# A change to a kernel

A Trainium2 kernel in raw Bass. Each change is traced through the code before it is run; then its result is given, and at the end why.

## The inputs

From the reference program:

~~~python
kernel_name = 'mk_seq_preln_d1_jaxref_r8_c0f7f3'
~~~

The reference program's inputs, by name, type and shape:

~~~text
L0_attn_x: float32 [4, 512, 128]
L0_attn_W_rvk: float32 [384, 128]
L0_attn_W_out: float32 [128, 128]
L0_attn_time_decay: float32 [128]
L0_attn_time_first: float32 [128]
L0_ffn_Wqkv: float32 [6, 128, 3072]
L0_ffn_q_scale: float32 [6, 64]
L0_ffn_k_scale: float32 [6, 64]
L0_ffn_Wo: float32 [6, 1024, 128]
L0_ffn_ln_g: float32 [6, 128]
L0_ffn_ln_b: float32 [6, 128]
L0_ffn_W1: float32 [6, 128, 682]
L0_ffn_b1: float32 [6, 682]
L0_ffn_W2: float32 [6, 341, 128]
L0_ffn_b2: float32 [6, 128]
~~~

## The kernel

This version passes the check below. Parts that the changes do not touch are left out, as marked.

~~~python
from contextlib import ExitStack
import numpy as np
import concourse.bass as bass
from concourse import mybir
F32 = mybir.dt.float32
F32R = mybir.dt.float32r
BF16 = mybir.dt.bfloat16
I32 = mybir.dt.int32
ALU = mybir.AluOpType
ACT = mybir.ActivationFunctionType
AX = mybir.AxisListType
P = 128
BATCH, SEQ = 4, 512
DEPTH, HEADS, DH, WINDOW = 6, 16, 64, 32
INNER = HEADS * DH
NBLK = SEQ // P
NWIN = P // WINDOW
ITEMS = DEPTH * BATCH
BLOCKS = ITEMS * NBLK
# ... lines 20 to 27 left out
NHID = len(HID)
# ... lines 29 to 32 left out
def shape_constants():
# ... lines 34 to 40 left out
    power = (t - SEQ // 2) / np.float32(WINDOW // 2)
# ... lines 42 to 50 left out
    q = np.arange(P)[:, None] % WINDOW
    j = np.arange(2 * WINDOW)[None, :]
    own = np.where((j >= q) & (j <= q + WINDOW), 0.0, MASKED)
    first = np.where(j < WINDOW, MASKED, own)
# ... lines 55 to 60 left out
def need(eng, sem, value, most=None):
    value = value if most is None else min(value, most)
    if value > 0:
        eng.wait_ge(sem, value)
# ... lines 65 to 115 left out
def build(nc, x, w_rvk, w_out, time_decay, time_first, w_qkv, q_scale, k_scale, w_o, ln_g, ln_b,
          w_1, b_1, w_2, b_2, ident_in, center_in, rot_in, mask_in, out):
    x_res_dram = nc.dram_tensor("x_res_scratch", (P, BATCH, SEQ), F32, kind="Internal").ap()
    with ExitStack() as whole:
# ... lines 120 to 123 left out
        bank = [whole.enter_context(nc.psum_tensor(f"bank{i}", [P, 512], F32)) for i in range(6)]
        wide = whole.enter_context(nc.psum_tensor("wide", [P, 2, 512], F32))
# ... lines 126 to 143 left out
def time_mixing(nc, weights, w_qkv, bank, x, w_rvk, w_out, time_decay, time_first, q_scale, k_scale,
# ... lines 145 to 148 left out
    with ExitStack() as ctx:
# ... lines 150 to 268 left out
        def _(dve):
# ... lines 270 to 343 left out
            def residual(b):
                if not finished_here(b):
                    return
                p = b % 2
                dve.wait_ge(o_ready, b + 1)
                dve.wait_ge(xt_evac, 2 * b + 2)
                need(dve, stored[p], 16 * (b // 2))
                need(dve, cen_ready, b - 1)
                dve.tensor_tensor(x_res[:, p], bank[5][:], x_t[:, b], ALU.add).then_inc(res_ready, 1)
# ... lines 353 to 384 left out
            for b in range(BATCH):
                scan_state(b)
                residual(b - 1)
# ... lines 388 to 479 left out
        def _(pe):
            def turn_x(b):
# ... lines 482 to 485 left out
                for j in range(NBLK):
                    mm = pe.transpose(bank[0][:, j * P:(j + 1) * P], xn[:, b * NBLK + j, :], ident[:])
                mm.then_inc(xt_ready, 1)
                pe.wait_ge(loaded_x[b], 16)
                need(pe, xt_evac, 2 * b)
                for j in range(NBLK):
                    mm = pe.transpose(bank[1][:, j * P:(j + 1) * P], x_nat[:, b * NBLK + j, :], ident[:])
                mm.then_inc(xt_ready, 1)
# ... lines 494 to 503 left out
            def centre(b):
# ... lines 505 to 512 left out
                for j in range(NBLK):
                    mm = pe.matmul(bank[7][:, j:j + 1], xsq[:, p, j * P:(j + 1) * P], mean_col[:], start=True, stop=True)
                mm.then_inc(st_ready, 1)
# ... lines 516 to 521 left out
            def widen(b):
# ... lines 523 to 525 left out
                for j in range(NBLK):
                    mm = pe.transpose(bank[7][:, j * P:(j + 1) * P],
                                      rstd2[:, b % 2, j:j + 1].to_broadcast([P, P]), ident[:])
                mm.then_inc(bc_ready, 1)
            pe.wait_ge(loaded_w, 32)
            for j in range(3):
                mm = pe.transpose(bank[7][:, j * P:(j + 1) * P], w_rvk_nat[:, j, :], ident[:])
            mm.then_inc(w_t_ready, 1)
# ... lines 534 to 550 left out
def transformer(nc, bank, wide, weights, w_qkv, q_scale, k_scale, w_o, w_1, w_2, ident, center, mean_col, x_state, vecs, qk_rows,
# ... lines 552 to 556 left out
    STEPS = BLOCKS + TAIL_STEPS
    PAD = WINDOW
    NORMS = QK_CHUNKS * HPC
    N_CONST = 9
    HELD = ITEMS - 2
    SINES = 3
    FIRST_SPLIT = 3 * NBLK
    with ExitStack() as ctx:
# ... lines 565 to 600 left out
        projected, qk_turned, scored, p_turned = sems("projected", 6), sems("qk_turned", 4), sem("scored"), sems("p_turned", 2)
# ... lines 602 to 609 left out
        v_taken, squared, qk_taken = sems("v_taken", 2), sems("squared", 4), sems("qk_taken", 4)
        exp_done, p_taken, o_taken = sems("exp_done", 2), sems("p_taken", 2), sems("o_taken", 2)
        xs_copied, xs2_ready, cen_taken = sem("xs_copied"), sem("xs2_ready"), sem("cen_taken")
        xn_ready, gelu_done = sem("xn_ready"), sem("gelu_done")
        added, normed, xs_ready = sems("added", 4), sems("normed", 4), sem("xs_ready")
        raw_used, tables_ready = weights.raw_used, weights.tables_ready
        def live(g):
            return 0 <= g < BLOCKS
        def real(item):
            return 0 <= item < ITEMS
        def layer_of(item):
            return item // BATCH
        def last(item):
            return ITEMS - BATCH <= item < ITEMS
        def batch_slot(item):
            return x_state[:, item % BATCH, :]
        def gate_bank(m, j):
            if m == HELD:
                return bank[1]
            return bank[(6, 1, 3)[j]] if m == ITEMS - 1 else bank[5]
        def up_bank(m, j):
            if m == HELD:
                return bank[0]
            return bank[(4, 0, 2)[j]] if m == ITEMS - 1 else bank[4]
        def gated_of(m, j):
            if m == HELD and j > 0:
                return probs[:, 0, j - 1, :]
# ... lines 637 to 642 stand in the diff
            return g + 1 if live(g) else BLOCKS + 1
        def bank_of(c):
            return bank[c % 2]
        block = ctx.enter_context(nc.Block())
        @block.sync
        def _(sp):
            def move_v(g):
                if not live(g):
                    return
                item, t = divmod(g, NBLK)
                sp.wait_ge(v_taken[0], g + 1)
                sp.wait_ge(v_taken[1], g + 1)
                sp.dma_start(v[PAD:P, t, 0, :, :], v[0:P - PAD, t, 1, :, :]).then_inc(v_moved[t], 16)
                if t > 0:
                    sp.dma_start(v[0:PAD, t, 0, :, :], v[P - PAD:P, t - 1, 1, :, :]).then_inc(v_moved[t], 16)
            def load_w_o(layer):
                need(sp, wo_done, BATCH * NBLK * (layer - 1))
                sp.dma_start(w_o_s[:, layer % 2, :, :], w_o[layer].rearrange("(p r) n -> r p n", r=P)).then_inc(w_o_loaded, 16)
            def load_w_1(layer):
                sp.wait_ge(raw_used, W_CHUNKS * (layer + 1))
                sp.dma_start(weights.raw[:].rearrange("p a c -> p (a c)")[:, 0:2 * DIM_INNER], w_1[layer]).then_inc(w_1_loaded, 16)
            def load_w_2(layer):
                need(sp, y_ready, BATCH * layer)
                sp.dma_start(w_2_s[:, 0:2, :], w_2[layer, 0:2 * P].rearrange("(j r) n -> r j n", r=P)).then_inc(w_2_loaded, 16)
                sp.dma_start(w_2_s[0:HID[2], 2, :], w_2[layer, 2 * P:]).then_inc(w_2_loaded, 16)
# ... lines 668 to 684 left out
            def behind_scores(step):
                need(sp, scored, 2 * (step - 1), 2 * BLOCKS)
# ... lines 687 to 723 left out
        def _(pool):
# ... lines 725 to 736 left out
            def normalise(g, c):
                if not live(g):
                    return
                pool.wait_ge(rooted, g + 1)
                pool.wait_ge(added[c], g + 1)
                view = qk[:, g % 2, c, :].rearrange("p (h d) -> p h d", d=DH)
                pool.tensor_tensor(view, view, rnorm[:, g % 2, c * HPC:(c + 1) * HPC].unsqueeze(2)
                                   .to_broadcast([P, HPC, DH]), ALU.mult).then_inc(normed[c], 1)
# ... lines 745 to 758 left out
            for step in range(STEPS):
# ... lines 760 to 783 left out
                normalise(step - 1, 3)
# ... lines 785 to 787 left out
                normalise(step - 1, 0)
# ... lines 789 to 795 left out
                normalise(step - 1, 2)
# ... lines 797 to 805 left out
                normalise(step - 1, 1)
# ... lines 807 to 817 left out
        def _(dve):
# ... lines 819 to 881 left out
            def maximum(g, r):
                if not live(g):
                    return
                dve.wait_ge(scored, 2 * (g + 1))
                dve.tensor_reduce(row_max[:, r, :], bank[4 + r][:].rearrange("p (s k) -> p s k", k=2 * WINDOW),
                                  AX.X, ALU.max).then_inc(maxed[r], 1)
            def shift(g, r):
                if not live(g):
                    return
                dve.wait_ge(maxed[r], g + 1)
                need(dve, p_turned[r], g - 1)
                dve.tensor_tensor(probs[:, g % 2, r, :].rearrange("p (s k) -> p s k", k=2 * WINDOW),
                                  bank[4 + r][:].rearrange("p (s k) -> p s k", k=2 * WINDOW),
                                  row_max[:, r, :].unsqueeze(2).to_broadcast([P, HPC, 2 * WINDOW]),
                                  ALU.subtract).then_inc(shifted[r], 1)
            def normalise(g, m):
                if not live(g):
                    return
                sums = wide[:, :, 0:4 * (DH + 1)].rearrange("p w (s d) -> p w s d", d=DH + 1)
                dve.wait_ge(weighed[m], 2 * (g + 1))
                dve.reciprocal(row_sum[:, m, :, :].unsqueeze(3), sums[:, :, :, DH:DH + 1]).then_inc(inverted[m], 1)
                dve.wait_ge(inverted[m], g + 1)
                need(dve, o_turned[m], g)
                dve.tensor_tensor(o[:, m, :, :, :], sums[:, :, :, 0:DH],
                                  row_sum[:, m, :, :].unsqueeze(3).to_broadcast([P, 2, 4, DH]),
                                  ALU.mult).then_inc(o_normed[m], 1)
            def residual(g):
                if not live(g):
                    return
                item, t = divmod(g, NBLK)
                cols = slice(P * t, P * (t + 1))
                dve.wait_ge(wo_done, g + 1)
                dve.tensor_tensor(x1[:, item % 2, cols], bank[4][:, 0:P], batch_slot(item)[:, cols],
                                  ALU.add).then_inc(x1_done, 1)
# ... lines 916 to 933 left out
                dve.wait_ge(rstd_wide, m + 1)
                dve.wait_ge(cen_taken, 2 * (m + 1))
                need(dve, up_ready, NHID * m)
                dve.scalar_tensor_tensor(xn[:], xc[:], vecs[:, LN_G, layer_of(m):layer_of(m) + 1], bank[4][:],
                                         ALU.mult, ALU.mult).then_inc(xn_scaled, 1)
            def gate(m, j):
                if not real(m):
                    return
                n = HID[j]
                dve.wait_ge(gelu_done, NHID * m + j + 1)
                dve.wait_ge(up_ready, NHID * m + j + 1)
                need(dve, y_ready, m)
                dve.scalar_tensor_tensor(hidden[0:n, j, :], up_bank(m, j)[0:n, :],
                                         vecs[0:n, B1_UP + j, layer_of(m):layer_of(m) + 1],
                                         gated_of(m, j)[0:n, :], ALU.add, ALU.mult).then_inc(hidden_ready, 1)
            def finish_item(m):
                if not real(m):
                    return
                dve.wait_ge(y_ready, m + 1)
                dve.wait_ge(x1_done, NBLK * (m + 1))
                if last(m):
                    dve.wait_ge(x1_full, m % BATCH + 1)
                dve.scalar_tensor_tensor(batch_slot(m), bank[5][:], vecs[:, B2, layer_of(m):layer_of(m) + 1],
                                         x1[:, m % 2, :], ALU.add, ALU.add).then_inc(x2_done, 1)
# ... lines 958 to 963 stand in the diff
                rotate(step, 0)
                if step == BLOCKS + 4:
                    gate(HELD, 2)
                if t == 0:
                    scale_xn(item - 2)
                if step == BLOCKS + 4:
                    finish_item(HELD)
# ... lines 971 to 978 stand in the diff
                if step == 1:
                    late_state()
                maximum(step - 2, 0)
                maximum(step - 2, 1)
                shift(step - 2, 0)
                sum_squares(step, 0)
                shift(step - 2, 1)
                rotate(step, 2)
                residual(step - 3)
                sum_squares(step, 1)
                rotate(step, 3)
                if t == 0 and not held:
                    gate(item - 2, 0)
                if step == BLOCKS + 3:
                    gate(HELD, 1)
                if t == 3:
                    take_var(item - 1)
                sum_squares(step, 2)
                if t == 1 and not held:
                    finish_item(item - 2)
                sum_squares(step, 3)
                if step == 0:
                    late_var()
                normalise(step - 2, 0)
        @block.scalar
        def _(act):
# ... lines 1005 to 1020 left out
            def take_v(g, n):
# ... lines 1022 to 1029 left out
                act.copy(v[:, t, 1, n * HPC:(n + 1) * HPC, 0:DH],
                         bank_of(c)[:].rearrange("p (h d) -> p h d", d=DH)).then_inc(v_taken[n], 1)
# ... lines 1032 to 1036 left out
                act.activation(squares[:, c % 2, :], bank_of(Q0 + c)[:], ACT.Square).then_inc(squared[c], 1)
            def take_qk(g, c):
                if not live(g):
                    return
                t = g % NBLK
                act.wait_ge(qk_turned[c], g + 1)
                need(act, scored, 2 * g)
                pairs = slice(4 * (c % 2), 4 * (c % 2) + 4)
                dst = q_t[:, pairs, :] if c < 2 else k_t[:, pairs, PAD + P * t:PAD + P * (t + 1)]
                act.copy(dst, bank[2 + c % 2][:].rearrange("p (h d) -> p h d", d=P)).then_inc(qk_taken[c], 1)
            def exponentiate(g, r):
                if not live(g):
                    return
                act.wait_ge(shifted[r], g + 1)
                act.activation(probs[:, g % 2, r, :], probs[:, g % 2, r, :], ACT.Exp, scale=QK_SCALE).then_inc(exp_done[r], 1)
            def take_probs(g, r):
                if not live(g):
                    return
                act.wait_ge(p_turned[r], g + 1)
                need(act, weighed[1], 2 * g)
                act.copy(p_t[:, r, :, :], bank[2 + r][:].rearrange("p (s q) -> p s q", q=P)).then_inc(p_taken[r], 1)
            def take_o(g, m):
                if not live(g):
                    return
                act.wait_ge(o_turned[m], g + 1)
# ... lines 1062 to 1068 stand in the diff
                act.wait_ge(x1_done, NBLK * (m + 1))
                need(act, centred, m)
                act.copy(xs2[0:half, :], x1[0:half, m % 2, :]).then_inc(xs2_ready, 1)
                act.copy(xs2[half:P, 1:SEQ], x1[half:P, m % 2, 0:SEQ - 1]).then_inc(xs2_ready, 1)
            def take_centred(m):
                if not real(m):
                    return
                act.wait_ge(centred, m + 1)
                need(act, hidden_ready, NHID * m if m < ITEMS - 1 else NHID * HELD + 1)
                if m < ITEMS - 1:
                    need(act, up_ready, NHID * m)
                else:
                    act.wait_ge(xn_ready, m)
                act.activation(xsq[:], bank[5][:], ACT.Square).then_inc(cen_taken, 1)
                act.copy(xc[:], bank[5][:]).then_inc(cen_taken, 1)
            def late_centred():
                act.wait_ge(late.cen_ready, BATCH)
                act.activation(late.xsq, bank[6][:], ACT.Square).then_inc(late.cen_evac, 1)
                act.copy(late.xc, bank[6][:]).then_inc(late.cen_evac, 1)
            def bias_xn(m):
                if not real(m):
                    return
                act.wait_ge(xn_scaled, m + 1)
                bias = vecs[:, LN_B, layer_of(m):layer_of(m) + 1]
                act.activation(xn_hi[:], xn[:], ACT.Identity, bias=bias).then_inc(xn_copied, 1)
                act.wait_ge(xn_copied, 2 * m + 1)
                act.activation(xn[:], xn[:], ACT.Identity, bias=bias).then_inc(xn_copied, 1)
            def gelu(m, j):
                if not real(m):
                    return
                n = HID[j]
                act.wait_ge(gate_ready, NHID * m + j + 1)
                if j == 0:
                    act.wait_ge(var_done, m + 1)
                need(act, hidden_ready, NHID * m + j - (m == ITEMS - 1 and j > 0))
                if m == HELD and j > 0:
                    act.wait_ge(p_turned[j - 1], BLOCKS)
                act.activation(gated_of(m, j)[0:n, :], gate_bank(m, j)[0:n, :], ACT.Gelu,
                               bias=vecs[0:n, B1_GATE + j, layer_of(m):layer_of(m) + 1]).then_inc(gelu_done, 1)
            def take_out(m):
                if not last(m):
                    return
                b = m % BATCH
                act.wait_ge(out_turned, b + 1)
                if b < BATCH - 1:
                    need(act, out_stored, 16 * b)
                else:
                    act.wait_ge(summed[2], BLOCKS)
                act.copy(o_nat_of(b).rearrange("p j c -> p (j c)"), out_bank(m)[:]).then_inc(out_taken, 1)
            act.wait_ge(constants_ready, N_CONST)
            shift_tokens(0, 0)
            shift_tokens(0, 1)
# ... lines 1121 to 1126 stand in the diff
                    shift_tokens(item + 1, 0)
                if t == 3:
                    shift_tail(item - 1)
                if step == BLOCKS + 3:
                    gelu(HELD, 1)
                take_v(step, 0)
                take_qk(step - 2, 0)
                if t == 1 and not held:
                    gelu(item - 2, 2)
                if step == BLOCKS + 5:
                    take_out(HELD)
                take_qk(step - 2, 1)
                if t == 0:
                    bias_xn(item - 2)
                if t == 3:
                    take_centred(item - 1)
                if step == BLOCKS + 3:
                    gelu(HELD, 2)
                square(step, 0)
                take_o(step - 3, 0)
                square(step, 1)
                if step == 0:
                    late_centred()
                take_o(step - 3, 1)
                exponentiate(step - 2, 0)
                take_qk(step - 1, 3)
                exponentiate(step - 2, 1)
                if t == 0 and item > 0:
                    shift_tokens(item, 1)
                square(step, 2)
                take_probs(step - 2, 0)
                take_probs(step - 2, 1)
                if t == 2 and not held:
# ... lines 1160 to 1167 stand in the diff
        @block.tensor
        def _(pe):
            def lean(step, t):
                return 3 * NBLK <= step < BLOCKS and step % NBLK == t
            def project(g, c):
                if not live(g):
                    return
                item, t = divmod(g, NBLK)
                if t == 0:
                    pe.wait_ge(raw_used, W_CHUNKS * layer_of(item) + c + 1)
                if t % 2 == 0 and c == 0:
                    pe.wait_ge(xs_ready, 2 * item + t // 2 + 1)
                    if g == 0:
                        pe.wait_ge(constants_ready, N_CONST)
                if c == V0:
                    need(pe, squared[3], g)
                if c == Q0:
                    need(pe, v_taken[1], g)
                if c == Q1:
                    pe.wait_ge(v_taken[0], g + 1)
                if c >= K0:
                    pe.wait_ge(squared[c - 2 - Q0], g + 1)
                l_hi, l_lo = xs_hi[:, P * t:P * (t + 1)], xs_lo[:, P * t:P * (t + 1)]
                n = weights.slot(layer_of(item), c)
# ... lines 1192 to 1199 left out
            def late_variance():
                pe.wait_ge(late.cen_evac, 2 * BATCH - 1)
                for j in range(NBLK):
                    mm = pe.matmul(bank[7][:, j:j + 1], late.xsq[:, j * P:(j + 1) * P], mean_col[:], start=True, stop=True)
                mm.then_inc(late.st_ready, 1)
            def late_widen():
                pe.wait_ge(late.seeded, BATCH)
                pe.wait_ge(rooted, 1)
                for j in range(NBLK):
                    mm = pe.transpose(bank[7][:, j * P:(j + 1) * P],
                                      rnorm[:, 0, NORMS + j:NORMS + j + 1].to_broadcast([P, P]), ident[:])
                mm.then_inc(late.bc_ready, 1)
            def turn_qk(g, c, before, value):
                if not live(g):
                    return
                pe.wait_ge(normed[c], g + 1)
                if not (c == Q1 - Q0 and lean(g + 1, 2)):
                    need(pe, before, value)
                for j in range(4):
                    mm = pe.transpose(bank[2 + c % 2][:, j * P:(j + 1) * P],
                                      qk[:, g % 2, c, j * P:(j + 1) * P], ident[:])
                mm.then_inc(qk_turned[c], 1)
# ... lines 1222 to 1229 left out
            def score(g, step):
                if not live(g):
                    return
                item, t = divmod(step, NBLK)
                if not lean(step, 3):
                    for c in range(QK_CHUNKS):
                        pe.wait_ge(qk_taken[c], g + 1)
                    need(pe, x1_done, g - 1)
                    need(pe, shifted[0], g)
                    need(pe, shifted[1], g)
                if t == 0:
                    need(pe, xn_scaled, item - 1, ITEMS)
                if t == 1:
                    need(pe, hidden_ready, NHID * (item - 1), NHID * HELD)
                if t == 2:
                    need(pe, x2_done, item - 1, ITEMS)
                if t == 3:
                    need(pe, cen_taken, 2 * item, 2 * ITEMS)
                if t == 0:
                    need(pe, var_taken, item - 1, ITEMS)
                for h in range(4):
                    for r in range(2):
                        row = slice(DH * r, DH * (r + 1))
                        cuts = mask_cuts(step, 2 * h + r)
                        for part, cols in enumerate(map(slice, cuts, cuts[1:])):
                            pe.matmul(bank[4 + r][WINDOW * h:WINDOW * (h + 1), cols], ident_bf[row, DH * r:DH * r + WINDOW],
                                      mask_bf[row, min(g % NBLK, 1), cols], start=(part == 0), stop=True,
                                      skip_group_check=(part > 0))
                tok = P * (g % NBLK)
                for s in range(2):
                    for place in range(NWIN):
                        w = 2 * (place % 2) + place // 2
                        col = (NWIN * s + place) * 2 * WINDOW
                        for h in range(4):
                            pair = 4 * s + h
                            for r in range(2):
                                row = slice(DH * r, DH * (r + 1))
                                mm = pe.matmul(bank[4 + r][WINDOW * h:WINDOW * (h + 1), col:col + 2 * WINDOW],
                                               q_t[row, pair, WINDOW * w:WINDOW * (w + 1)],
                                               k_t[row, pair, tok + WINDOW * w:tok + WINDOW * w + 2 * WINDOW],
                                               start=False, stop=True, skip_group_check=True)
                                if s == 1 and place == NWIN - 1 and h == 3:
                                    mm.then_inc(scored, 1)
            def turn_probs(g, r):
                if not live(g):
                    return
                pe.wait_ge(exp_done[r], g + 1)
                if r == 0:
                    if not lean(g + 2, 2):
                        need(pe, o_taken[0], g)
# ... lines 1280 to 1286 stand in the diff
            def weigh(g, m):
                if not live(g):
                    return
                item, t = divmod(g, NBLK)
                if m == 0:
                    pe.wait_ge(p_taken[1], g + 1)
                    pe.wait_ge(v_moved[t], (16 if t == 0 else 32) * (item + 1))
                    if not lean(g + 2, 2):
                        pe.wait_ge(p_taken[0], g + 1)
                        need(pe, o_normed[1], g)
                    if g == 0:
                        pe.wait_ge(late.xl_ready, BATCH)
                else:
                    pe.wait_ge(o_normed[0], g + 1)
                for s in range(2):
                    for r in range(2):
                        quad = 2 * s + r
                        for h in range(4):
                            for w in range(2):
                                row = slice(2 * WINDOW * w, 2 * WINDOW * (w + 1))
                                mm = pe.matmul(wide[WINDOW * h:WINDOW * (h + 1), w, quad * (DH + 1):(quad + 1) * (DH + 1)],
                                               p_t[row, r, 2 * s + m, WINDOW * h:WINDOW * (h + 1)],
                                               v[row, t, m, 8 * s + 2 * h + r, :], start=True, stop=True)
                                if quad == 3 and h == 3:
                                    mm.then_inc(weighed[m], 1)
            def turn_o(g, m):
                if not live(g):
# ... lines 1314 to 1326 stand in the diff
                if not live(g):
                    return
                layer = layer_of(g // NBLK)
                if not lean(g + 3, 2):
                    pe.wait_ge(w_o_loaded, 16 * (layer + 1))
                    pe.wait_ge(o_taken[0], g + 1)
                    pe.wait_ge(o_taken[1], g + 1)
                    need(pe, x1_done, g)
                need(pe, shifted[0], g + 2, BLOCKS)
                for p in range(PAIRS):
                    mm = pe.matmul(bank[4][:, 0:P], w_o_s[:, layer % 2, p, :], o_t[:, g % 2, p, :],
                                   start=(p == 0), stop=(p == PAIRS - 1))
                mm.then_inc(wo_done, 1)
            def centre(m):
                if not real(m):
                    return
                pe.wait_ge(xs2_ready, 2 * (m + 1))
                if not lean(NBLK * (m + 1) + 3, 3):
                    need(pe, shifted[1], NBLK * (m + 1) + 1, BLOCKS)
                    need(pe, x2_done, m, HELD)
                need(pe, out_taken, m - (ITEMS - BATCH), BATCH - 2)
                pe.matmul(bank[5][:], center[:], xs2[:], start=True, stop=True).then_inc(centred, 1)
            def variance(m):
                if not real(m):
                    return
                pe.wait_ge(cen_taken, 2 * (m + 1))
                need(pe, x1_done, NBLK * (m + 1) + 1, BLOCKS)
                for j in range(NBLK):
                    mm = pe.matmul(bank[4][:, j:j + 1], xsq[:, j * P:(j + 1) * P], mean_col[:], start=True, stop=True)
                mm.then_inc(var_done, 1)
            def widen_rstd(m):
# ... lines 1358 to 1361 left out
                for j in range(NBLK):
                    mm = pe.transpose(bank[4][:, j * P:(j + 1) * P],
                                      rnorm[:, g % 2, NORMS + j:NORMS + j + 1].to_broadcast([P, P]), ident[:])
                mm.then_inc(rstd_wide, 1)
            def expand(m, j):
                if not real(m):
                    return
                if j == 0:
                    pe.wait_ge(w_1_split, 4 * (layer_of(m) + 1))
                    pe.wait_ge(xn_copied, 2 * m + 1)
                    if m == HELD:
                        pe.wait_ge(v_taken[1], BLOCKS)
                        pe.wait_ge(squared[3], BLOCKS)
                    elif m == ITEMS - 1:
                        pe.wait_ge(o_normed[1], BLOCKS)
                        pe.wait_ge(x1_done, BLOCKS)
                    else:
                        need(pe, shifted[1], NBLK * (m + 2) - 1, BLOCKS)
                        need(pe, x1_done, NBLK * (m + 2) - 2, BLOCKS)
                elif m < ITEMS - 1:
                    pe.wait_ge(hidden_ready, NHID * m + j)
                elif j == 1:
                    pe.wait_ge(hidden_ready, NHID * m)
                else:
                    pe.wait_ge(o_taken[0], BLOCKS)
                    pe.wait_ge(o_taken[1], BLOCKS)
                sides = ((gate_bank(m, j), NHID + j, gate_ready), (up_bank(m, j), j, up_ready))
                def from_hi(dst, tile):
                    pe.matmul(dst[:], w_1_hi[:, tile, :], xn_hi[:], start=True, stop=False)
                    pe.matmul(dst[:], w_1_lo[:, tile, :], xn_hi[:], start=False, stop=False)
                def from_lo(dst, tile, signal):
                    pe.matmul(dst[:], w_1_hi[:, tile, :], xn_lo[:], start=False, stop=True).then_inc(signal, 1)
                if j == 0:
                    for dst, tile, signal in sides:
                        from_hi(dst, tile)
                    pe.wait_ge(xn_ready, m + 1)
                    for dst, tile, signal in sides:
                        from_lo(dst, tile, signal)
                else:
                    for dst, tile, signal in sides:
                        from_hi(dst, tile)
                        from_lo(dst, tile, signal)
            def contract(m):
                if not real(m):
                    return
                pe.wait_ge(w_2_loaded, 32 * (layer_of(m) + 1))
                if m < ITEMS - 1:
                    pe.wait_ge(hidden_ready, NHID * (m + 1))
                if m >= HELD:
                    pe.wait_ge(cen_taken, 2 * ITEMS)
                    need(pe, x2_done, m, HELD + 1)
                need(pe, shifted[1], NBLK * (m + 2), BLOCKS)
                for j in range(NHID):
                    n = HID[j]
                    if m == ITEMS - 1:
                        pe.wait_ge(hidden_ready, NHID * m + j + 1)
                    mm = pe.matmul(bank[5][:], w_2_s[0:n, j, :], hidden[0:n, j, :], start=(j == 0), stop=(j == NHID - 1))
                mm.then_inc(y_ready, 1)
            def keep_busy(n):
                for _ in range(n):
                    pe.matmul(wide[:, 1, :], ident_bf[:], mask_bf[:, 1, :], start=True, stop=True)
            def turn_out(m):
                if not last(m):
                    return
                pe.wait_ge(x2_done, m + 1)
                need(pe, shifted[1], NBLK * (m + 2) + 1, BLOCKS)
                for j in range(NBLK):
                    mm = pe.transpose(out_bank(m)[:, j * P:(j + 1) * P], batch_slot(m)[:, j * P:(j + 1) * P], ident[:])
                mm.then_inc(out_turned, 1)
# ... lines 1431 to 1436 stand in the diff
                if t == 1 and not held:
                    expand(item - 2, 2)
                if t == 3:
                    centre(item - 1)
                if step == 0:
                    late_output()
                weigh(step - 3, 1)
                if step == BLOCKS + 4:
                    expand(HELD, 2)
                if t == 0:
                    widen_rstd(item - 2)
                if step == BLOCKS + 4:
# ... lines 1449 to 1456 stand in the diff
                project(step, K1)
                if step == 0:
                    late_variance()
                if step == 1:
# ... lines 1461 to 1468 stand in the diff
                    contract(item - 2)
                turn_probs(step - 2, 0)
                turn_probs(step - 2, 1)
                if t == 0 and not held:
                    expand(item - 2, 0)
                if t == 2 and not held:
                    turn_out(item - 2)
                if step == BLOCKS + 3:
                    keep_busy(4)
                if t == 3:
                    variance(item - 1)
                project(step, V1)
# ... lines 1481 to 1488 stand in the diff
        "L0_ffn_Wqkv", "L0_ffn_q_scale", "L0_ffn_k_scale", "L0_ffn_Wo", "L0_ffn_ln_g", "L0_ffn_ln_b",
        "L0_ffn_W1", "L0_ffn_b1", "L0_ffn_W2", "L0_ffn_b2"]
def kernel(**inputs):
    import numpy as _np
    import concourse.bacc as _bacc
    from concourse import mybir as _mybir
    from concourse.bass_utils import run_bass_kernel_spmd as _run
    nc = _bacc.Bacc("TRN2", target_bir_lowering=False, num_devices=1)
    arrays, args = {}, []
    for name in _INS:
        arrays[f"in_{name}"] = _np.ascontiguousarray(inputs[name])
    for name, a in shape_constants().items():
        arrays[f"const_{name}"] = a
    for name, a in arrays.items():
        args.append(nc.dram_tensor(name, a.shape, _mybir.dt.from_np(a.dtype), kind="ExternalInput").ap())
    args.append(nc.dram_tensor("out_0", (BATCH, SEQ, P), F32, kind="ExternalOutput").ap())
    build(nc, *args)
    r = _run(nc, [arrays], core_ids=[0])
    return r.results[0]["out_0"]
~~~

## The check

Each version is built for the chip and then run in the instruction-level simulator with its race detector on. The run must end, and the outputs must be finite and agree with the reference within bounds. A version can fail by a data race, a semaphore race, a deadlock, NaN or inf, wrong values, a read of memory that it has not written, or a refusal by the build. The simulator fills memory that was never written with NaN and refuses most reads of bytes that still belong to an earlier tile.

## Change 1, to the kernel above

~~~diff
--- before.py
+++ after.py
@@ -637,6 +637,8 @@
             return xs2 if m == ITEMS - 1 and j == 1 else gated
         def out_bank(m):
             return bank[7] if m == HELD else bank[5]
+        def o_bank(g, m):
+            return bank[1] if g == BLOCKS - 2 and m == 1 else bank[2 + m]
         def o_nat_of(b):
             return squares[:, 0, :].rearrange("p (j c) -> p j c", c=P) if b == BATCH - 1 else o_nat
         def root_count(g):
@@ -958,6 +960,20 @@
             for step in range(STEPS):
                 item, t = divmod(step, NBLK)
                 held = item - 2 == HELD
+                if step == BLOCKS + 1:
+                    maximum(BLOCKS - 1, 0)
+                    maximum(BLOCKS - 1, 1)
+                    shift(BLOCKS - 1, 0)
+                    shift(BLOCKS - 1, 1)
+                    normalise(BLOCKS - 2, 1)
+                    normalise(BLOCKS - 1, 0)
+                    residual(BLOCKS - 2)
+                    continue
+                if step == BLOCKS + 2:
+                    normalise(BLOCKS - 1, 1)
+                    gate(HELD, 0)
+                    residual(BLOCKS - 1)
+                    continue
                 if t == 1 and not held:
                     gate(item - 2, 1)
                 root(step - 1)
@@ -971,8 +987,6 @@
                 if t == 1 and not held:
                     gate(item - 2, 2)
                 normalise(step - 3, 1)
-                if step == BLOCKS + 2:
-                    gate(HELD, 0)
                 rotate(step, 1)
                 if step == 0:
                     late_residual()
@@ -1062,7 +1076,7 @@
                 need(act, wo_done, g - 1)
                 dst = o_t[:, g % 2, :, :].rearrange("p a (w m q) -> p w m a q", w=2, q=WINDOW)
                 act.copy(dst[:, :, m, :, :],
-                         bank[2 + m][:].rearrange("p (w a q) -> p w a q", w=2, q=WINDOW)).then_inc(o_taken[m], 1)
+                         o_bank(g, m)[:].rearrange("p (w a q) -> p w a q", w=2, q=WINDOW)).then_inc(o_taken[m], 1)
             def shift_tail(m):
                 if not real(m):
                     return
@@ -1121,6 +1135,21 @@
             for step in range(STEPS):
                 item, t = divmod(step, NBLK)
                 held = item - 2 == HELD
+                if step == BLOCKS + 1:
+                    take_qk(BLOCKS - 1, 0)
+                    take_qk(BLOCKS - 1, 1)
+                    take_o(BLOCKS - 2, 0)
+                    exponentiate(BLOCKS - 1, 0)
+                    exponentiate(BLOCKS - 1, 1)
+                    take_probs(BLOCKS - 1, 0)
+                    take_probs(BLOCKS - 1, 1)
+                    take_o(BLOCKS - 2, 1)
+                    continue
+                if step == BLOCKS + 2:
+                    take_o(BLOCKS - 1, 0)
+                    take_o(BLOCKS - 1, 1)
+                    gelu(HELD, 0)
+                    continue
                 if t == 1 and not held:
                     gelu(item - 2, 1)
                 if t == 2:
@@ -1160,8 +1189,6 @@
                     take_out(item - 2)
                 if t == 0 and not held:
                     gelu(item - 2, 0)
-                if step == BLOCKS + 1:
-                    gelu(HELD, 0)
                 square(step, 3)
                 take_qk(step - 1, 2)
                 take_v(step, 1)
@@ -1280,7 +1307,7 @@
                 else:
                     need(pe, qk_taken[3], g + 2, BLOCKS)
                     if g + 2 > BLOCKS:
-                        need(pe, o_taken[1], g)
+                        pe.wait_ge(qk_taken[1], BLOCKS)
                 for j in range(4):
                     mm = pe.transpose(bank[2 + r][:, j * P:(j + 1) * P], probs[:, g % 2, r, j * P:(j + 1) * P], ident[:])
                 mm.then_inc(p_turned[r], 1)
@@ -1314,13 +1341,14 @@
                     return
                 if m == 1 or not lean(g + 3, 3):
                     pe.wait_ge(o_normed[m], g + 1)
-                if m == 0 or not lean(g + 3, 2):
-                    need(pe, qk_taken[m], g + 2, BLOCKS)
+                need(pe, qk_taken[m], g + 2, BLOCKS)
                 if g + 2 > BLOCKS:
                     pe.wait_ge(p_taken[m], g + 1)
+                if g == BLOCKS - 2 and m == 1:
+                    pe.wait_ge(v_taken[1], BLOCKS)
                 for w in range(2):
                     for s in range(2):
-                        mm = pe.transpose(bank[2 + m][:, (2 * w + s) * P:(2 * w + s + 1) * P],
+                        mm = pe.transpose(o_bank(g, m)[:, (2 * w + s) * P:(2 * w + s + 1) * P],
                                           o[:, m, w, 2 * s:2 * s + 2, :].rearrange("p r d -> p (r d)"), ident[:])
                 mm.then_inc(o_turned[m], 1)
             def merge_heads(g):
@@ -1431,6 +1459,25 @@
             for step in range(STEPS):
                 item, t = divmod(step, NBLK)
                 held = item - 2 == HELD
+                if step == BLOCKS + 1:
+                    turn_qk(BLOCKS - 1, 0, qk_taken[2], BLOCKS)
+                    turn_o(BLOCKS - 2, 0)
+                    score(BLOCKS - 1, step)
+                    weigh(BLOCKS - 2, 1)
+                    turn_probs(BLOCKS - 1, 0)
+                    turn_probs(BLOCKS - 1, 1)
+                    turn_o(BLOCKS - 2, 1)
+                    weigh(BLOCKS - 1, 0)
+                    merge_heads(BLOCKS - 2)
+                    continue
+                if step == BLOCKS + 2:
+                    weigh(BLOCKS - 1, 1)
+                    turn_o(BLOCKS - 1, 0)
+                    expand(HELD, 0)
+                    turn_o(BLOCKS - 1, 1)
+                    merge_heads(BLOCKS - 1)
+                    expand(HELD, 1)
+                    continue
                 turn_qk(step - 2, 0, qk_taken[2], step - 1)
                 project(step, V0)
                 project(step, Q0)
@@ -1449,8 +1496,8 @@
                     contract(HELD)
                 project(step, Q1)
                 turn_o(step - 3, 0)
+                turn_o(step - 3, 1)
                 score(step - 2, step)
-                turn_o(step - 3, 1)
                 project(step, K0)
                 if step == 0:
                     late_centre()
@@ -1461,8 +1508,6 @@
                     late_widen()
                 turn_qk(step - 1, 3, o_taken[1], step - 2)
                 merge_heads(step - 3)
-                if step == BLOCKS + 2:
-                    expand(HELD, 1)
                 if step == BLOCKS + 5:
                     turn_out(HELD)
                 if t == 1 and not held:
@@ -1481,8 +1526,6 @@
                 turn_qk(step - 1, 2, p_taken[0], step - 1)
                 weigh(step - 2, 0)
                 turn_qk(step - 1, 1, p_taken[1], step - 1)
-                if step == BLOCKS + 1:
-                    expand(HELD, 0)
                 if t == 0 and not held:
                     expand(item - 2, 1)
 _INS = ["L0_attn_x", "L0_attn_W_rvk", "L0_attn_W_out", "L0_attn_time_decay", "L0_attn_time_first",
~~~

### Trace

1. The hunks in order, with BLOCKS = 96, ITEMS = 24, HELD = 22, NHID = 3.
 - `o_bank(g, m)`: bank 1 for (94, 1), else bank 2+m.
 - DVE: own bodies for steps 97 and 98, each ending in `continue`; `gate(HELD, 0)` moves within step 98.
 - ACT: `take_o` reads `o_bank`; own bodies for 97 and 98; `gelu(HELD, 0)` moves from 97 to 98.
 - PE: `turn_probs(95, 1)` waits on `qk_taken[1]` instead of `o_taken[1]`; `turn_o` always waits on `qk_taken[m]`, writes `o_bank`, and for (94, 1) waits `v_taken[1]` ≥ 96.
 - PE: own bodies for 97 and 98; `turn_o(step-3, 1)` goes before `score` in every other step; `expand(HELD, 0)` moves from 97 to 98, `expand(HELD, 1)` stays in 98.

2. What do the `continue`s drop? Step 97 has t = 1, item = 24, held true; step 98 has t = 2. PE: `project(97)` and `turn_qk(96, ·)` are not live; the t == 1 and t == 2 calls are guarded by `not held`; `centre`, `variance` and `widen_rstd` need t = 3 or 0. The rest, `weigh`, `turn_o`, `score`, `merge_heads`, `turn_probs` and `turn_qk(95, 0)`, is listed again. ACT lists two `take_qk`, four `take_o`, two `exponentiate`, two `take_probs` and `gelu`. On DVE `root(96)` and `root(97)` go. The body of `root` is left out, but `root_count` gives 97 for any dead g, one extra root; item 23's variance is taken at step 99, so that root belongs to step 100. `shift_tokens(25, 0)` names no item. Nothing live is seen to be lost.

3. Could the general move of `turn_o(g, 1)` break a data order? It writes bank 3, last filled by `turn_qk(g+1, 1)`. At step 14 (t = 2, g = 11) the old code skipped the `qk_taken[1]` wait because `score` had already waited. Now `need(pe, qk_taken[m], g + 2, BLOCKS)` asks for 13, which `take_qk(12, 1)` gives. At step 15 `score` skips its `qk_taken`, `x1_done` and `shifted` waits as lean, but the moved instruction adds a wait before it and removes none. `merge_heads` keeps its own waits or follows `turn_qk(step-1, 3, o_taken[1], step-2)`. The order holds.

4. Could that move make a cycle? `turn_o(g, 1)` needs `normalise(g, 1)` on DVE, which needs `weigh(g, 1)`, earlier in the same PE step. In front of that DVE call are `root`, `rotate(step, 0)`, at t = 0 `scale_xn` and at t = 1 two gates. `scale_xn` needs `widen_rstd`, and the gates need `expand`, both issued before `turn_o`. `maximum(step-2, ·)`, which needs `score`, comes after `normalise`. The ACT side needs only `take_qk(step-2, 1)`, whose transposes were issued in the previous PE step. For steps 0 to 2 `turn_o` is not live. No printed line closes a cycle.

5. Step 97, front part. `turn_qk(95, 0)` fills bank 2 after `qk_taken[2]` = 96. `turn_o(94, 0)` writes the same bank after `qk_taken[0]` = 96, and `o_normed[0]` = 95 came in step 96. `score(95)` waits for all `qk_taken` = 96, `x1_done` ≥ 94, `shifted` ≥ 95, and `hidden_ready` ≥ min(69, 66) = 66, met by item 21's gates in steps 92 and 93. `weigh(94, 1)` overwrites `wide` after `o_normed[0]` ≥ 95. DVE starts with `maximum(95)` and `shift(95)`, which need only `scored` = 192 and `p_turned` ≥ 94. ACT runs `take_qk`, `take_o(94, 0)`, then the exponentials. All are satisfied in queue order.

6. Step 97, middle. `turn_probs(95, 0)` overwrites bank 2: `need(pe, o_taken[0], g)` is 95, after `take_o(94, 0)`. `turn_probs(95, 1)` overwrites bank 3 without the old `o_taken[1]` wait. Is anyone still to read bank 3? `turn_o(93, 1)` was read before `turn_qk(95, 3)` (`o_taken[1]` ≥ 94); chunks 3 and 1 of g = 95 are covered by `qk_taken[3]` and `qk_taken[1]` = 96; `turn_o(94, 1)` now lives in bank 1. `take_probs(95)` needs `weighed[1]` ≥ 190, given by `weigh(94, 1)` before.

7. Bank 1 for `turn_o(94, 1)`. The waits in `project` show bank 1 shared by Q0, K0 and V1: Q0 waits `v_taken[1]`, and V1 comes last. `v_taken[1]` ≥ 96 follows the copy of V1 of block 95, so the bank is drained. `o_normed[1]` = 95 comes from `normalise(94, 1)`, after DVE's shifts, with no PE dependence beyond `weigh(94, 1)`. The reader is `take_o(94, 1)` through the same `o_bank`, an ACT PSUM read of the same [P, 512] F32 shape. The fp32 transposes keep the dtype of the bank, so the operands stay legal.

8. The next writer of bank 1 is `expand(HELD, 0)`, through `gate_bank`. Its own waits, `v_taken[1]` and `squared[3]`, do not cover `take_o(94, 1)`. `weigh(95, 0)` waits `p_taken[1]`, which ACT issues before `take_o(94, 1)`, so that does not cover it either. `merge_heads(94)` does: lean(97) is false, so it waits `o_taken[1]` ≥ 95, and it precedes step 98 in the PE stream. The Trainium skill's PSUM page warns that two engines on one bank and quadrant collide without arbitration; here a completion semaphore separates them.

9. Step 97, end. `weigh(95, 0)` needs `p_taken` = 96 and `o_normed[1]` ≥ 95; both arrive. `merge_heads(94)` writes bank 4 after `shifted[0]` ≥ 96, so the scores are read. ACT reaches `take_o(94, 1)` after `take_probs(95, 1)`, both fed by PE instructions earlier than `merge_heads`. DVE's `normalise(95, 0)` needs `weighed[0]` = 192 and `o_turned[0]` ≥ 95, then `residual(94)` needs `wo_done` = 95. PE waits on neither inside the step, so it ends.

10. Step 98. `weigh(95, 1)` waits `o_normed[0]` = 96. `turn_o(95, 0)` waits `p_taken[0]` = 96, since 97 > 96, before bank 2. `expand(HELD, 0)` waits `xn_copied` ≥ 45 and `xn_ready` ≥ 23; `bias_xn(22)` ran in ACT step 96, while the Pool's part is left out but its loop is unchanged. `turn_o(95, 1)` takes bank 3 after `p_taken[1]`. `merge_heads(95)` waits `x1_done` ≥ 95, from step 97. `expand(HELD, 1)` waits `hidden_ready` ≥ 67. Does `gate(HELD, 0)` depend on it? The gate needs `gelu_done` 67, behind `take_o(95, ·)`, which needs only the two `turn_o`. It does not, so no cycle.

11. Step 99 on. `keep_busy` overwrites `wide` after PE passed `o_normed[1]` = 96 in `turn_o(95, 1)`. `variance(23)` uses bank 4 after `x1_done` = 96, and `centre(23)` follows `shift_tail(23)`, which needs the same. `gelu(HELD, 1)` writes `probs` after `p_turned` = 96. Counts of every semaphore end as before.

12. Weighing: the riskiest new access is `turn_o(94, 1)` in bank 1, between V1 of block 95 and the gate of item 22; `v_taken[1]` ≥ 96 closes the front and `o_taken[1]` in `merge_heads(94)` the back. No fault is found in the printed lines; the remaining doubt lies in `root` and the Pool loop, which are left out. The forecast is a pass.

Verdict before the run: it passes the check (chance of passing: 86 in 100).

### Result

The version passed the check.

## Why change 1 passed

A near version failed with a data race:

~~~text
PsumBankConflict: PSUM bank conflict (core 0): PE WRITE(bank3) and the earlier Activation READ(bank3) both use PSUM bank 3, partitions 0-31, and nothing orders them: the earlier instruction is Activation instruction #318 and engine PE is only synchronized with Activation instructions through #317.
Prior Instruction I-11935 : ACT TensorCopy wait:S[scored]>=24 out=[dt.float32@q_t_set+512:[[1024, 128], [1, 512]]] in=[dt.float32@bank3_set:[[512, 128], [1, 512]]]  update:S[qk_taken1]++1
[cut]
~~~

From that version to this one:

~~~diff
--- before.py
+++ after.py
@@ -1342,6 +1342,5 @@
                 if m == 1 or not lean(g + 3, 3):
                     pe.wait_ge(o_normed[m], g + 1)
-                if m == 0 or not lean(g + 3, 2):
-                    need(pe, qk_taken[m], g + 2, BLOCKS)
+                need(pe, qk_taken[m], g + 2, BLOCKS)
                 if g + 2 > BLOCKS:
                     pe.wait_ge(p_taken[m], g + 1)
~~~

The easiest place to break is the general move of `turn_o(step - 3, 1)` ahead of `score(step - 2, step)`. `turn_o(g, 1)` writes bank 3 (bank 1 only for g = 94), and bank 3 was last filled by `turn_qk(g+1, 1)` and is still read by ACT's `take_qk(g+1, 1)`. In the kernel before the change `if m == 0 or not lean(g + 3, 2)` could skip the wait when t = 2, because `score` ran first and itself waited for every `qk_taken[c]` ≥ its own g + 1, which is the same value. After the move that cover comes too late. The version now always runs `need(pe, qk_taken[m], g + 2, BLOCKS)`.

The near version keeps the skip. Its message names a PE write to bank 3 against an Activation read that waits `S[scored]>=24`. In `take_qk`, `need(act, scored, 2 * g)` gives g = 12 and the update of `qk_taken1` gives c = 1, so the step is 14, the first with `lean(14, 2)` true, and the wait that was skipped is `qk_taken[1]` ≥ 13. The PE writer is not printed; it is likely `turn_o(11, 1)`.

The deciding rule is the message's: a PE write and an earlier Activation read of one bank need an order. The Trainium skill's PSUM page says the same of the hardware, which does not arbitrate. The new bank 1 use is closed by `v_taken[1]` ≥ 96 before it and `o_taken[1]` ≥ 95 in `merge_heads(94)` after it.

The trace in hindsight. The forecast was right. Step 3 decided it, with the near version's exact case: step 14, g = 11, `qk_taken[1]` ≥ 13.

False, without changing the outcome:
Step 4, "needs only `take_qk(step-2, 1)`": ahead of `normalise`, `scale_xn` at t = 0 also waits on ACT's `cen_taken` and the gates at t = 1 on ACT's `gelu_done`; those ACT instructions come earlier in ACT's queue.
Step 5, "need only `scored` = 192 and `p_turned` ≥ 94": each `shift(95, r)` also waits `maxed[r]` ≥ 96, from the `maximum` ahead of it on DVE.
Step 7, "no PE dependence beyond `weigh(94, 1)`": `normalise(94, 1)` also needs `o_turned[1]` ≥ 94, and it queues behind `maximum(95)`, which needs `score(95)`. Both are earlier on PE.
Step 10, "needs only the two `turn_o`": `take_o(95, ·)` also needs `wo_done` ≥ 94, from `merge_heads(93)`.

Steps 2 and 10 rested on the left-out `root` and Pool lines; the result settles those doubts in the simulator.

To carry over. When an instruction is moved ahead of another on its queue, list the waits it used to inherit from that neighbour, and check each conditional skip of its own wait at the steps where the skip applies.
